# Layer-1 attention output projection recast as a seven-product block multiply, with PSUM banks and weight slots rearranged

A Trainium2 kernel in Tile, reviewed for correctness before it was run.

## The reference

~~~python
import numpy as np
import jax
import jax.numpy as jnp
def _softmax(x, axis=-1):
    return jax.nn.softmax(x, axis=axis)
def _gelu(x):
    return jax.nn.gelu(x, approximate=True)
def _silu(x):
    return jax.nn.silu(x)
def _sigmoid(x):
    return jax.nn.sigmoid(x)
def _layernorm(x, axis=-1, eps=1e-05):
    m = jnp.mean(x, axis=axis, keepdims=True)
    v = jnp.var(x, axis=axis, keepdims=True)
    return (x - m) / jnp.sqrt(v + eps)
def _scatter_add(tgt, idx, src, axis=0):
    return tgt.at[idx].add(src)
def _segment_sum(src, seg, n):
    return jax.ops.segment_sum(src, seg, n)
kernel_name = 'mk_seq_postln_d2_jaxref_r8_2a2c57'
def setup_inputs(seed: int=0):
    np.random.seed(seed)
    _w = jnp.asarray
    def _L0_attn_setup():
        import jax, jax.numpy as jnp
        import numpy as np
        B, S, H = (1, 256, 512)
        NH = 32
        Q_LORA, KV_LORA = (192, 64)
        QK_NOPE, QK_ROPE = (128, 64)
        Q_HEAD = QK_NOPE + QK_ROPE
        V_HEAD = 128
        key = jax.random.key(seed)
        ks = jax.random.split(key, 12)
        def lin(k, out_d, in_d):
            s = 1.0 / np.sqrt(in_d)
            return jax.random.uniform(k, (out_d, in_d), jnp.float32, -s, s)
        return {'hidden_size': jax.random.normal(ks[0], (B, S, H), jnp.float32), 'Wq_c': lin(ks[1], Q_LORA, H), 'bq_c': jnp.zeros((Q_LORA,), jnp.float32), 'Wq_up': lin(ks[2], NH * Q_HEAD, Q_LORA), 'bq_up': jnp.zeros((NH * Q_HEAD,), jnp.float32), 'Wkv_c': lin(ks[3], KV_LORA + QK_ROPE, H), 'bkv_c': jnp.zeros((KV_LORA + QK_ROPE,), jnp.float32), 'Wkv_up': lin(ks[4], NH * (QK_NOPE + V_HEAD), KV_LORA), 'bkv_up': jnp.zeros((NH * (QK_NOPE + V_HEAD),), jnp.float32), 'Wo': lin(ks[5], H, V_HEAD), 'bo': jnp.zeros((H,), jnp.float32)}
    _L0_attn_in = _L0_attn_setup()
    def _L0_ffn_setup():
        import jax, jax.numpy as jnp
        import numpy as np
        B, S, H, I = (4, 256, 512, 1376)
        def _dequant(wq, scale):
            return wq.astype(jnp.float32) * scale[:, None]
        key = jax.random.key(seed)
        ks = jax.random.split(key, 7)
        x = jax.random.normal(ks[0], (B, S, H), dtype=jnp.float32)
        gate_wq = jax.random.randint(ks[1], (I, H), -128, 128, dtype=jnp.int32)
        up_wq = jax.random.randint(ks[2], (I, H), -128, 128, dtype=jnp.int32)
        down_wq = jax.random.randint(ks[3], (H, I), -128, 128, dtype=jnp.int32)
        gate_scale = jax.random.uniform(ks[4], (I,), dtype=jnp.float32) * 0.01 + 0.0001
        up_scale = jax.random.uniform(ks[5], (I,), dtype=jnp.float32) * 0.01 + 0.0001
        down_scale = jax.random.uniform(ks[6], (H,), dtype=jnp.float32) * 0.01 + 0.0001
        return {'x': x, 'gate_wq': gate_wq, 'up_wq': up_wq, 'down_wq': down_wq, 'gate_scale': gate_scale, 'up_scale': up_scale, 'down_scale': down_scale}
    _L0_ffn_in = _L0_ffn_setup()
    def _L1_attn_setup():
        import jax, jax.numpy as jnp
        import numpy as np
        H = 32
        DN = 128
        DR = 64
        DV = 128
        DQ = DN + DR
        HID = 512
        NEG_INF = -1e+30
        key = jax.random.key(seed)
        k0, k1, k2, k3 = jax.random.split(key, 4)
        B, S = (4, 128)
        hidden_states = jax.random.normal(k0, (B, S, HID), dtype=jnp.float32)
        wq = jax.random.normal(k1, (HID, H * DQ), dtype=jnp.float32) * 0.02
        wkv = jax.random.normal(k2, (HID, H * (DN + DV) + DR), dtype=jnp.float32) * 0.02
        wo = jax.random.normal(k3, (H * DV, HID), dtype=jnp.float32) * 0.02
        return {'hidden_states': hidden_states, 'wq': wq, 'wkv': wkv, 'wo': wo}
    _L1_attn_in = _L1_attn_setup()
    def _L1_ffn_setup():
        import jax, jax.numpy as jnp
        import numpy as np
        import math
        E, DK, R = (8, 32, 16)
        SCALING = 16.0 / 16.0
        key = jax.random.key(seed)
        ks = jax.random.split(key, 7)
        Bt, S, Din, Dout = (4, 256, 512, 512)
        x = jax.random.normal(ks[0], (Bt, S, Din), jnp.float32)
        W = jax.random.normal(ks[1], (Dout, Din), jnp.float32) * 0.02
        b = jnp.zeros((Dout,), jnp.float32)
        Wq = jax.random.normal(ks[2], (E * DK, Din), jnp.float32) * 0.02
        Wk = jax.random.normal(ks[3], (E * DK, Din), jnp.float32) * 0.02
        A = jax.random.normal(ks[4], (E, R, Din), jnp.float32) * 0.02
        Bm = jax.random.normal(ks[5], (E, Dout, R), jnp.float32) * 0.02
        return {'x': x, 'W': W, 'b': b, 'Wq': Wq, 'Wk': Wk, 'A': A, 'Bm': Bm}
    _L1_ffn_in = _L1_ffn_setup()
    _d = {'L0_attn_hidden_size': _L0_attn_in['hidden_size'], 'L0_attn_Wq_c': _L0_attn_in['Wq_c'], 'L0_attn_bq_c': _L0_attn_in['bq_c'], 'L0_attn_Wq_up': _L0_attn_in['Wq_up'], 'L0_attn_bq_up': _L0_attn_in['bq_up'], 'L0_attn_Wkv_c': _L0_attn_in['Wkv_c'], 'L0_attn_bkv_c': _L0_attn_in['bkv_c'], 'L0_attn_Wkv_up': _L0_attn_in['Wkv_up'], 'L0_attn_bkv_up': _L0_attn_in['bkv_up'], 'L0_attn_Wo': _L0_attn_in['Wo'], 'L0_attn_bo': _L0_attn_in['bo'], 'L0_ffn_gate_wq': _L0_ffn_in['gate_wq'], 'L0_ffn_up_wq': _L0_ffn_in['up_wq'], 'L0_ffn_down_wq': _L0_ffn_in['down_wq'], 'L0_ffn_gate_scale': _L0_ffn_in['gate_scale'], 'L0_ffn_up_scale': _L0_ffn_in['up_scale'], 'L0_ffn_down_scale': _L0_ffn_in['down_scale'], 'L1_attn_wq': _L1_attn_in['wq'], 'L1_attn_wkv': _L1_attn_in['wkv'], 'L1_attn_wo': _L1_attn_in['wo'], 'L1_ffn_W': _L1_ffn_in['W'], 'L1_ffn_b': _L1_ffn_in['b'], 'L1_ffn_Wq': _L1_ffn_in['Wq'], 'L1_ffn_Wk': _L1_ffn_in['Wk'], 'L1_ffn_A': _L1_ffn_in['A'], 'L1_ffn_Bm': _L1_ffn_in['Bm']}
    _x0 = _d['L0_attn_hidden_size']
    _d['L0_attn_hidden_size'] = jax.random.normal(jax.random.fold_in(jax.random.key(seed), 1), (4, 256, 512), dtype=_x0.dtype)
    del _x0
    return _d
def reference(L0_attn_hidden_size, L0_attn_Wq_c, L0_attn_bq_c, L0_attn_Wq_up, L0_attn_bq_up, L0_attn_Wkv_c, L0_attn_bkv_c, L0_attn_Wkv_up, L0_attn_bkv_up, L0_attn_Wo, L0_attn_bo, L0_ffn_gate_wq, L0_ffn_up_wq, L0_ffn_down_wq, L0_ffn_gate_scale, L0_ffn_up_scale, L0_ffn_down_scale, L1_attn_wq, L1_attn_wkv, L1_attn_wo, L1_ffn_W, L1_ffn_b, L1_ffn_Wq, L1_ffn_Wk, L1_ffn_A, L1_ffn_Bm):
    def _L0_attn_ref(hidden_size, Wq_c, bq_c, Wq_up, bq_up, Wkv_c, bkv_c, Wkv_up, bkv_up, Wo, bo):
        import jax, jax.numpy as jnp
        import numpy as np
        B, S, H = (1, 256, 512)
        NH = 32
        Q_LORA, KV_LORA = (192, 64)
        QK_NOPE, QK_ROPE = (128, 64)
        Q_HEAD = QK_NOPE + QK_ROPE
        V_HEAD = 128
        b, s, _ = hidden_size.shape
        q_c = hidden_size @ Wq_c.T + bq_c
        q = (q_c @ Wq_up.T + bq_up).reshape(b, s, NH, Q_HEAD).transpose(0, 2, 1, 3)
        kv = hidden_size @ Wkv_c.T + bkv_c
        kv_nope, kv_rope = (kv[..., :KV_LORA], kv[..., KV_LORA:])
        kvu = (kv_nope @ Wkv_up.T + bkv_up).reshape(b, s, NH, QK_NOPE + V_HEAD).transpose(0, 2, 1, 3)
        k_nope, v = (kvu[..., :QK_NOPE], kvu[..., QK_NOPE:])
        k_rope = jnp.broadcast_to(kv_rope[:, None, :, :], (b, NH, s, QK_ROPE))
        k = jnp.concatenate([k_nope, k_rope], axis=-1)
        scores = jnp.einsum('bhqd,bhkd->bhqk', q, k) / np.sqrt(Q_HEAD)
        attn = jax.nn.softmax(scores, axis=-1)
        o = jnp.einsum('bhqk,bhkv->bhqv', attn, v)
        out = jnp.einsum('bhsv,Hv->bsH', o, Wo) + bo
        return out
    def _L0_ffn_ref(x, gate_wq, up_wq, down_wq, gate_scale, up_scale, down_scale):
        import jax, jax.numpy as jnp
        import numpy as np
        B, S, H, I = (4, 256, 512, 1376)
        def _dequant(wq, scale):
            return wq.astype(jnp.float32) * scale[:, None]
        gate_w = _dequant(gate_wq, gate_scale)
        up_w = _dequant(up_wq, up_scale)
        down_w = _dequant(down_wq, down_scale)
        gate = jax.nn.silu(jnp.einsum('bsh,ih->bsi', x, gate_w))
        up = jnp.einsum('bsh,ih->bsi', x, up_w)
        intermediate = gate * up
        return jnp.einsum('bsi,hi->bsh', intermediate, down_w)
    def _L1_attn_ref(hidden_states, wq, wkv, wo):
        import jax, jax.numpy as jnp
        import numpy as np
        H = 32
        DN = 128
        DR = 64
        DV = 128
        DQ = DN + DR
        HID = 512
        NEG_INF = -1e+30
        B, S, D = hidden_states.shape
        q = jnp.einsum('bsd,de->bse', hidden_states, wq).reshape(B, S, H, DQ)
        kv = jnp.einsum('bsd,de->bse', hidden_states, wkv)
        k = kv[..., :H * DN].reshape(B, S, H, DN)
        v = kv[..., H * DN:H * (DN + DV)].reshape(B, S, H, DV)
        scale = DQ ** (-0.5)
        scores = jnp.einsum('bqhd,bkhd->bhqk', q[..., :DN], k) * scale
        causal = jnp.tril(jnp.ones((S, S), dtype=bool))
        scores = jnp.where(causal[None, None], scores, NEG_INF)
        probs = jax.nn.softmax(scores, axis=-1)
        attn = jnp.einsum('bhqk,bkhd->bqhd', probs, v).reshape(B, S, H * DV)
        return jnp.einsum('bse,ed->bsd', attn, wo)
    def _L1_ffn_ref(x, W, b, Wq, Wk, A, Bm):
        import jax, jax.numpy as jnp
        import numpy as np
        import math
        E, DK, R = (8, 32, 16)
        SCALING = 16.0 / 16.0
        Bt, S, Din = x.shape
        result = jnp.einsum('bsi,oi->bso', x, W) + b
        q = jnp.einsum('bsi,ni->bsn', x, Wq).reshape(Bt, S, E, DK)
        k = jnp.einsum('bsi,ni->bsn', x, Wk).reshape(Bt, S, E, DK)
        scores = jnp.einsum('bsed,bsed->bse', q, k) / math.sqrt(DK)
        w = jax.nn.softmax(scores, axis=-1)
        h = jnp.einsum('bsi,eri->bser', x, A)
        combined = jnp.einsum('bse,bser,eor->bso', w, h, Bm) * SCALING
        return result + combined
    x = L0_attn_hidden_size
    x = _layernorm(x + _L0_attn_ref(x, L0_attn_Wq_c, L0_attn_bq_c, L0_attn_Wq_up, L0_attn_bq_up, L0_attn_Wkv_c, L0_attn_bkv_c, L0_attn_Wkv_up, L0_attn_bkv_up, L0_attn_Wo, L0_attn_bo), axis=-1)
    x = _layernorm(x + _L0_ffn_ref(x, L0_ffn_gate_wq, L0_ffn_up_wq, L0_ffn_down_wq, L0_ffn_gate_scale, L0_ffn_up_scale, L0_ffn_down_scale), axis=-1)
    x = _layernorm(x + _L1_attn_ref(x, L1_attn_wq, L1_attn_wkv, L1_attn_wo), axis=-1)
    x = _layernorm(x + _L1_ffn_ref(x, L1_ffn_W, L1_ffn_b, L1_ffn_Wq, L1_ffn_Wk, L1_ffn_A, L1_ffn_Bm), axis=-1)
    return x
_drawn_inputs = setup_inputs
def setup_inputs(seed=0):
    import zlib
    import numpy as np
    out = dict(_drawn_inputs(seed))
    spreads = {'L0_attn_bq_c': (0.0, 0.8),
     'L0_attn_bq_up': (0.0, 0.8),
     'L0_attn_bkv_c': (0.0, 0.1),
     'L0_attn_bkv_up': (0.0, 0.1),
     'L0_attn_bo': (0.0, 0.1),
     'L1_ffn_b': (0.0, 0.1)}
    factors = {'L1_attn_wq': 4.038,
     'L1_ffn_Wq': 8.0,
     'L1_ffn_Wk': 8.0,
     'L1_ffn_A': 4.771,
     'L1_ffn_Bm': 4.776}
    for name, (base, spread) in spreads.items():
        noise = np.random.default_rng([zlib.crc32(name.encode()), seed]).standard_normal(out[name].shape)
        drawn = base * np.exp(spread * noise) if base else spread * noise
        out[name] = jnp.asarray(drawn.astype(out[name].dtype))
    for name, factor in factors.items():
        out[name] = (out[name] * factor).astype(out[name].dtype)
    return out
~~~

## The kernel before

This version passed the check below.

~~~python
import math
from contextlib import ExitStack, contextmanager
import concourse.bass as bass
import concourse.tile as tile
from concourse import mybir
from concourse._compat import with_exitstack
from concourse.masks import make_identity
F32 = mybir.dt.float32
I32 = mybir.dt.int32
AF = mybir.ActivationFunctionType
ALU = mybir.AluOpType
AX = mybir.AxisListType
PSUM = bass.MemoryType.PSUM
P = 128
B, S, D = 4, 256, 512
N = B * S
NT = N // P
DC = D // P
NH = 32
GH = 4
NG = NH // GH
DN, DR, DV = 128, 64, 128
RQ, RKV = 192, 64
RQ2 = RQ // 2
I = 1376
IW = [min(P, I - c) for c in range(0, I, P)]
NI = len(IW)
E, DK, R = 8, 32, 16
EPS = 1e-5
NEG = -1e30
QSCALE = 1.0 / math.sqrt(DN + DR)
@with_exitstack
def tile_decoder2(ctx: ExitStack, tc: tile.TileContext, a: dict, out: bass.AP):
    nc = tc.nc
    const = ctx.enter_context(tc.tile_pool(name="const", bufs=1))
    small = ctx.enter_context(tc.tile_pool(name="small", bufs=4))
    ps = {}
    @contextmanager
    def banks(name, **bufs):
        with tc.tile_pool(name=name, bufs=1, space=PSUM) as pool:
            ps["pool"], ps["bufs"] = pool, bufs
            yield
    def bank(tag, shape=(P, 512)):
        return ps["pool"].tile(list(shape), F32, tag=tag, name=f"ps_{tag}", bufs=ps["bufs"][tag])
    def wload(tag, shape, src):
        t = wts.tile(shape, F32, tag=tag, name=f"w_{tag}")
        nc.sync.dma_start(out=t, in_=src)
        return t
    def mm(o, pairs):
        for i, (l, r) in enumerate(pairs):
            nc.tensor.matmul(o, l, r, start=(i == 0), stop=(i == len(pairs) - 1))
    ident = const.tile([P, P], F32, name="ident")
    make_identity(nc, ident)
    mask = const.tile([P, 2, P], F32, name="mask")
    nc.gpsimd.memset(mask, 0.0)
    nc.gpsimd.affine_select(
        out=mask, in_=mask, pattern=[[0, 2], [-1, P]], compare_op=ALU.is_ge,
        fill=NEG, base=0, channel_multiplier=1,
    )
    x = const.tile([P, NT, D], F32, name="x")
    xT = const.tile([P, DC, N], F32, name="xT")
    fb = const.tile([P, D], F32, name="fb")
    gsc = const.tile([P, NI], F32, name="gsc")
    usc = const.tile([P, NI], F32, name="usc")
    def layernorm(t, transposed=True):
        xt = x[:, t, :]
        st = small.tile([P, 6], F32, name="st")
        nc.vector.bn_stats(st, xt)
        mv = small.tile([P, 2], F32, name="mv")
        nc.vector.bn_aggr(mv, st)
        ve = small.tile([P, 1], F32, name="ve")
        nc.vector.tensor_scalar(ve, mv[:, 1:2], EPS, None, ALU.add)
        sd = small.tile([P, 1], F32, name="sd")
        nc.scalar.activation(sd, ve, AF.Sqrt)
        rs = small.tile([P, 1], F32, name="rs")
        nc.vector.reciprocal(rs, sd)
        nc.vector.tensor_scalar(xt, xt, mv[:, 0:1], rs, ALU.subtract, ALU.mult)
        if transposed:
            tp = bank("t", (P, DC, P))
            for d in range(DC):
                nc.tensor.transpose(tp[:, d, :], x[:, t, d * P:(d + 1) * P], ident)
            nc.vector.tensor_copy(xT[:, :, t * P:(t + 1) * P], tp)
    NP = NH // 2
    FP = 4
    LW = DR + RKV + 1
    ps0 = ExitStack()
    ps0.enter_context(banks("ps0", p=2, s=2, t=2, o=2))
    with tc.tile_pool(name="l0", bufs=1) as l0, tc.tile_pool(name="l0b", bufs=2) as l0b:
        wkn = l0.tile([P, NH, RKV + 1], F32, name="wkn")
        nc.sync.dma_start(out=wkn, in_=a["wkn"])
        wm = l0.tile([RQ2 + 1, 2, NH, LW], F32, name="wm")
        def load_qn(g):
            t = l0b.tile([P, GH, RQ + 1], F32, tag="wqn", name="wqn", bufs=3)
            nc.sync.dma_start(out=t, in_=a["wqn"][:, g * GH:(g + 1) * GH, :])
            return t
        wqc = l0.tile([P, DC, RQ], F32, name="wqc")
        wkvc = l0.tile([P, DC, DR + RKV], F32, name="wkvc")
        cb = l0.tile([P, 3], F32, name="cb")
        wvl = l0.tile([P, NP, DV], F32, name="wvl")
        bv = l0.tile([P, NH], F32, name="bv")
        wo0 = l0.tile([P, D], F32, name="wo0")
        for g in range(NG):
            wqn = load_qn(g)
            if g == 1:
                nc.sync.dma_start(out=wqc, in_=a["wqc"])
                nc.sync.dma_start(out=wkvc, in_=a["wkvc"])
                nc.sync.dma_start(out=cb[:RQ2, 0:2], in_=a["bqc"])
                nc.sync.dma_start(out=cb[:, 2:3], in_=a["bkvc"])
            if g >= 4:
                nc.sync.dma_start(out=xT[:, g - 4, :], in_=a["xT"][:, g - 4, :])
            heads = slice(g * GH, (g + 1) * GH)
            for m in range(2):
                rows_m = RQ2 + m
                pj = bank("p", (P, GH, RKV + 1))
                for hh in range(GH):
                    mm(pj[:rows_m, hh, :], [
                        (wqn[:, hh, m * RQ2:m * RQ2 + rows_m], wkn[:, g * GH + hh, :])
                    ])
                if m == 0:
                    nc.scalar.copy(wm[:rows_m, m, heads, DR:], pj[:rows_m])
                else:
                    nc.vector.tensor_copy(wm[:rows_m, m, heads, DR:], pj[:rows_m])
        nc.sync.dma_start(out=wm[:RQ2, 0, :, :DR], in_=a["wqr0"])
        nc.sync.dma_start(out=wm[:, 1, :, :DR], in_=a["wqr1"])
        nc.sync.dma_start(out=bv, in_=a["bv"])
        nc.sync.dma_start(out=wvl, in_=a["wvl"])
        nc.sync.dma_start(out=x, in_=a["x"])
        bo = l0.tile([P, D], F32, name="bo")
        nc.sync.dma_start(out=bo, in_=a["rows"][:, 0, :])
        nc.sync.dma_start(out=fb, in_=a["rows"][:, 2, :])
        nc.sync.dma_start(out=wo0, in_=a["wo0"])
        nc.sync.dma_start(out=gsc, in_=a["gsc"])
        nc.sync.dma_start(out=usc, in_=a["usc"])
        qcT = l0.tile([RQ2 + 1, 2, N], F32, name="qcT")
        kT = l0.tile([P, N], F32, name="kT")
        cN = l0.tile([P, NT, RKV], F32, name="cN")
        nc.vector.memset(qcT[RQ2:RQ2 + 1, 1, :], 1.0)
        for hf in range(2):
            cols = bass.ts(hf, 512)
            for m in range(2):
                pj = bank("p")
                mm(pj[:RQ2], [(wqc[:, c, m * RQ2:(m + 1) * RQ2], xT[:, c, cols]) for c in range(DC)])
                nc.vector.tensor_scalar(qcT[:RQ2, m, cols], pj[:RQ2], cb[:RQ2, m:m + 1], None, ALU.add)
            pj = bank("p")
            mm(pj, [(wkvc[:, c, :], xT[:, c, cols]) for c in range(DC)])
            nc.vector.tensor_scalar(kT[:, cols], pj, cb[:, 2:3], None, ALU.add)
        qh = {}
        def q_unit(h, hf):
            if h not in qh:
                qh[h] = l0b.tile([P, N], F32, tag=f"qh{h % 2}", name=f"qh{h}")
            cols = bass.ts(hf, 512)
            pj = bank("p")
            mm(pj, [
                (wm[:RQ2, 0, h, :P], qcT[:RQ2, 0, cols]),
                (wm[:, 1, h, :P], qcT[:, 1, cols]),
            ])
            nc.scalar.activation(qh[h][:, cols], pj, AF.Copy, scale=QSCALE)
        for u in [(h, hf) for h in range(2) for hf in range(2)]:
            q_unit(*u)
        beta = l0.tile([P, NT, NH], F32, name="beta")
        for t in range(NT):
            toks = bass.ts(t, P)
            pj = bank("p", (P, NH))
            mm(pj, [
                (qcT[:RQ2, 0, toks], wm[:RQ2, 0, :, P]),
                (qcT[:, 1, toks], wm[:, 1, :, P]),
            ])
            nc.scalar.activation(beta[:, t, :], pj, AF.Copy, scale=QSCALE)
        for t in range(NT):
            tp = bank("t", (P, P))
            nc.tensor.transpose(tp, kT[:, bass.ts(t, P)], ident)
            nc.vector.tensor_copy(cN[:, t, :], tp[:, DR:])
        for t in range(NT):
            nc.gpsimd.tensor_tensor(x[:, t, :], x[:, t, :], bo, ALU.add)
        bvs = l0.tile([P, 1], F32, name="bvs")
        nc.vector.tensor_reduce(bvs, bv, AX.X, ALU.add)
        oacc = l0.tile([P, N], F32, name="oacc")
        def scores0(j, b):
            keys = bass.ts(b, S)
            scs = []
            for h in (2 * j, 2 * j + 1):
                sc = bank("s", (P, 2, S))
                for qt in range(2):
                    mm(sc[:, qt, :], [(qh[h][:, bass.ts(2 * b + qt, P)], kT[:, keys])])
                scs.append(sc)
            nmx = small.tile([P, 2, 2], F32, name="nmx")
            for i, sc in enumerate(scs):
                nc.vector.tensor_reduce(nmx[:, i, :], sc, AX.X, ALU.max, negate=True)
            be = beta[:, 2 * b:2 * b + 2, 2 * j:2 * j + 2].rearrange("p t h -> p h t")
            nmb = small.tile([P, 2, 2], F32, name="nmb")
            nc.vector.tensor_tensor(nmb, nmx, be, ALU.subtract)
            bias = small.tile([P, 2, 2], F32, name="ebias")
            nc.vector.tensor_tensor(bias, nmb, be, ALU.add)
            pr = l0b.tile([P, 2, 2, S], F32, tag="pr", name="pr")
            sm = small.tile([P, 2, 2], F32, name="sm")
            for i, sc in enumerate(scs):
                for qt in range(2):
                    nc.scalar.activation(
                        pr[:, i, qt, :], sc[:, qt, :], AF.Exp, bias=bias[:, i, qt:qt + 1],
                        accum_out=sm[:, i, qt:qt + 1],
                    )
            return pr, sm
        def softmax0(pr, sm):
            rc = small.tile([P, 2, 2], F32, name="rc")
            for i in range(2):
                nc.vector.reciprocal(rc[:, i, :], sm[:, i, :])
                for qt in range(2):
                    nc.vector.tensor_scalar(
                        pr[:, i, qt, :], pr[:, i, qt, :], rc[:, i, qt:qt + 1], None, ALU.mult
                    )
            return pr
        def transposes0(pr):
            pTs = []
            for i in range(2):
                tp = bank("t", (P, 2, S))
                for kt in range(2):
                    for qt in range(2):
                        nc.tensor.transpose(
                            tp[:, kt, qt * P:(qt + 1) * P], pr[:, i, qt, kt * P:(kt + 1) * P], ident
                        )
                pT = l0b.tile([P, 2, S], F32, tag=f"pT{i}", name=f"pT{i}")
                nc.vector.tensor_copy(pT, tp)
                pTs.append(pT)
            return pTs
        pc = {}
        def output0(j, b, pTs):
            if j not in pc:
                pc[j] = l0b.tile([P, N], F32, tag="pc", name=f"pc{j}", bufs=2 * FP)
            po = bank("o", (P, S))
            for kt in range(2):
                for i in range(2):
                    nc.tensor.matmul(
                        po[i * RKV:(i + 1) * RKV, :], cN[:, 2 * b + kt, :], pTs[i][:, kt, :],
                        start=(kt == 0), stop=(kt == 1),
                    )
            nc.scalar.copy(pc[j][:, bass.ts(b, S)], po)
        def value_unit(j0, hf):
            cols = bass.ts(hf, 512)
            pj = bank("p")
            mm(pj, [(wvl[:, j, :], pc[j][:, cols]) for j in range(j0, j0 + FP)])
            if j0 == 0:
                nc.vector.tensor_scalar(oacc[:, cols], pj, bvs, None, ALU.add)
            else:
                nc.vector.tensor_tensor(oacc[:, cols], pj, oacc[:, cols], ALU.add)
        pending, flush = None, []
        for j in range(NP):
            todo = [(h, hf) for h in (2 * j + 2, 2 * j + 3) for hf in range(2)] if j + 1 < NP else []
            for b in range(B):
                pr, sm = scores0(j, b)
                if pending:
                    pTs = transposes0(pending[2])
                if todo:
                    q_unit(*todo.pop(0))
                if flush and b >= 2:
                    value_unit(*flush.pop(0))
                if pending:
                    output0(pending[0], pending[1], pTs)
                pending = (j, b, softmax0(pr, sm))
            if j % FP == FP - 1:
                flush += [(j + 1 - FP, hf) for hf in range(2)]
        output0(pending[0], pending[1], transposes0(pending[2]))
        for u in flush:
            value_unit(*u)
        for t in range(NT):
            pj = bank("p")
            mm(pj, [(oacc[:, t * P:(t + 1) * P], wo0)])
            nc.vector.tensor_tensor(x[:, t, :], pj, x[:, t, :], ALU.add)
            layernorm(t)
    wts = ctx.enter_context(tc.tile_pool(name="wts", bufs=2))
    def load_pair(tag, name, j):
        g, c0 = j // 2, (j % 2) * 2 * DN
        return wload(tag, [P, DC, 2 * DN], a[name][g, :, :, c0:c0 + 2 * DN])
    def load_v(g):
        t = wts.tile([P, DC, GH * DV], F32, tag="wc", name="w_wc", bufs=1)
        nc.sync.dma_start(out=t, in_=a["wv1"][g])
        return t
    with tc.tile_pool(name="f0", bufs=1) as f0, tc.tile_pool(name="f0b", bufs=2) as f0b:
        dsc = f0.tile([P, D], F32, name="dsc")
        nc.sync.dma_start(out=dsc, in_=a["rows"][:, 1, :])
        wd = f0.tile([P, NI, D], F32, name="wd")
        hT = [f0.tile([P, N], F32, tag=f"hT{c}", name=f"hT{c}") for c in range(NI)]
        def load_int(dst, src, w, name, shape):
            wi = f0b.tile(shape, I32, tag="wi" + name, name="wi" + name)
            nc.sync.dma_start(out=wi[:w], in_=src)
            nc.gpsimd.tensor_copy(dst, wi[:w])
        def load_gu(c):
            w, got = IW[c], []
            for name in ("wg", "wu"):
                wf = f0b.tile([P, DC, w], F32, tag=name, name=name)
                src = a[name][:, c * DC * P:c * DC * P + DC * w].rearrange("p (d i) -> p d i", d=DC)
                load_int(wf, src, P, name, [P, DC, w])
                got.append(wf)
            return got
        ahead = load_gu(0)
        for c, w in enumerate(IW):
            wg, wu = ahead
            if c + 1 < NI:
                ahead = load_gu(c + 1)
            load_int(wd[:w, c, :], a["wd"][c * P:c * P + w, :], w, "wd", [P, D])
            for hf in range(2):
                cols = bass.ts(hf, 512)
                pg = bank("p")
                mm(pg[:w], [(wg[:, d, :], xT[:, d, cols]) for d in range(DC)])
                pu = bank("s")
                mm(pu[:w], [(wu[:, d, :], xT[:, d, cols]) for d in range(DC)])
                sg = f0b.tile([P, 512], F32, name="sg")
                nc.scalar.activation(sg[:w], pg[:w], AF.Silu, scale=gsc[:w, c:c + 1])
                nc.vector.scalar_tensor_tensor(
                    hT[c][:w, cols], pu[:w], usc[:w, c:c + 1], sg[:w], ALU.mult, ALU.mult
                )
        wq, wk, wv, wo = {0: load_pair("wa", "wq1", 0)}, {0: load_pair("wb", "wk1", 0)}, {0: load_v(0)}, {}
        for t in range(NT):
            po = bank("o")
            mm(po, [(hT[c][:w, t * P:(t + 1) * P], wd[:w, c, :]) for c, w in enumerate(IW)])
            y = f0b.tile([P, D], F32, name="y")
            nc.vector.tensor_tensor(y, po, dsc, ALU.mult)
            nc.gpsimd.tensor_tensor(x[:, t, :], x[:, t, :], y, ALU.add)
            layernorm(t)
    ps0.close()
    HN = N // 2
    with banks("ps1", b0=1, b1=1, b2=1, q=1, s=2, t=1, o=1), \
            tc.tile_pool(name="l1", bufs=2) as l1, tc.tile_pool(name="l1x", bufs=1) as l1x:
        qn, kn, v, att = {}, {}, {}, {}
        def xblock(k, m):
            return xT[:, 2 * k:2 * k + 2, m * HN:(m + 1) * HN]
        def xcomb(name, l, r):
            t = l1x.tile([P, 2, HN], F32, name=name)
            nc.vector.tensor_tensor(t, l, r, ALU.subtract)
            return t
        t3 = xcomb("t3", xblock(1, 1), xblock(0, 1))
        t1 = xblock(0, 1)
        nc.vector.tensor_tensor(t1, t1, xblock(0, 0), ALU.subtract)
        t2 = xcomb("t2", xblock(1, 1), t1)
        t4 = xcomb("t4", xblock(1, 0), t2)
        right = (xblock(0, 0), t2, xblock(1, 0), t3, t1, t4, xblock(1, 1))
        def left(w, n, tag, bufs):
            l11, l12 = w[:, 0:2, 0:n], w[:, 2:4, 0:n]
            l21, l22 = w[:, 0:2, n:2 * n], w[:, 2:4, n:2 * n]
            c = l1.tile([P, 4, 2, n], F32, tag=tag, name=f"c_{tag}", bufs=bufs)
            s1, s2, s3, s4 = (c[:, i] for i in range(4))
            nc.gpsimd.tensor_tensor(s1, l21, l22, ALU.add)
            nc.gpsimd.tensor_tensor(s2, s1, l11, ALU.subtract)
            nc.gpsimd.tensor_tensor(s3, l11, l21, ALU.subtract)
            nc.gpsimd.tensor_tensor(s4, l12, s2, ALU.subtract)
            return (l11, s2, l12, s3, s1, l22, s4)
        def seven(multiply, shape, dst, scale=1.0):
            st = {}
            def tmp(name):
                t = l1.tile([P, *shape], F32, tag=name, name=name)
                st[name] = t
                return t
            def product(i, tag, first):
                if first:
                    st[tag] = bank(tag, (P, *shape))
                multiply(i, st[tag], first)
                return st[tag]
            def plus(out, acc, other):
                nc.vector.scalar_tensor_tensor(out, acc, scale, st[other], ALU.mult, ALU.add)
            return [
                lambda: nc.scalar.activation(tmp("p1"), product(0, "b0", True), AF.Copy, scale=scale),
                lambda: plus(tmp("u2"), product(1, "b1", True), "p1"),
                lambda: nc.scalar.activation(dst(0, 0), product(2, "b0", False), AF.Copy, scale=scale),
                lambda: plus(tmp("u3"), product(3, "b1", False), "p1"),
                lambda: plus(dst(1, 1), product(4, "b2", True), "u3"),
                lambda: plus(dst(1, 0), product(5, "b1", False), "p1"),
                lambda: plus(dst(0, 1), product(6, "b2", False), "u2"),
            ]
        def qk_units(j):
            if j >= NP:
                return []
            units = []
            for w, tag, store, scale in ((wq, "cq", qn, QSCALE), (wk, "ck", kn, 1.0)):
                lhs = left(w[j], DN, tag, 1)
                for n in range(2):
                    store[2 * j + n] = l1.tile([P, N], F32, tag=f"{tag}o{n}", name=f"{tag}{2 * j + n}")
                def multiply(i, acc, first, lhs=lhs):
                    for k in range(2):
                        nc.tensor.matmul(
                            acc, lhs[i][:, k, :], right[i][:, k, :],
                            start=first and k == 0, stop=k == 1, skip_group_check=True,
                        )
                def dst(n, m, store=store):
                    return store[2 * j + n][:, m * HN:(m + 1) * HN]
                units += seven(multiply, (HN,), dst, scale)
            return units
        def v_units(g):
            if g >= NG:
                return []
            n = 2 * DV
            lhs = left(wv[g], n, "cv", 1)
            v[g] = l1.tile([P, NT, GH * DV], F32, tag="v", name=f"v{g}")
            units = []
            for t0 in (0, 2):
                def multiply(i, acc, first, t0=t0):
                    for tt in range(2):
                        for k in range(2):
                            nc.tensor.matmul(
                                acc[:, tt, :], right[i][:, k, (t0 + tt) * P:(t0 + tt + 1) * P],
                                lhs[i][:, k, :], start=first and tt == 0 and k == 0,
                                stop=k == 1, skip_group_check=True,
                            )
                def dst(nn, m, t0=t0):
                    return v[g][:, 4 * m + t0:4 * m + t0 + 2, nn * n:(nn + 1) * n]
                units += seven(multiply, (2, n), dst)
            return units
        def o_unit(j, t):
            pj = bank("q")
            mm(pj, [(att[j][:, i, t * P:(t + 1) * P], wo[j][:, i, :]) for i in range(2)])
            nc.vector.tensor_tensor(x[:, t, :], pj, x[:, t, :], ALU.add)
        def scores1(h, b):
            sc = bank("s", (P, 3, P))
            q0, q1 = bass.ts(2 * b, P), bass.ts(2 * b + 1, P)
            mm(sc[:, 0, :], [(qn[h][:, q0], kn[h][:, q0])])
            mm(sc[:, 1:3, :], [(qn[h][:, q1], kn[h][:, b * S:(b + 1) * S])])
            diag = sc[:, 0:3:2, :]
            nc.vector.tensor_tensor(diag, diag, mask, ALU.add)
            nmx = small.tile([P, 2], F32, name="nmx")
            parts = (slice(0, 1), slice(1, 3))
            for qt, pt in enumerate(parts):
                nc.vector.tensor_reduce(nmx[:, qt:qt + 1], sc[:, pt, :], AX.XY, ALU.max, negate=True)
            pr = l1.tile([P, 3, P], F32, tag="pr", name="pr", bufs=3)
            sm = small.tile([P, 2], F32, name="sm")
            for qt, pt in enumerate(parts):
                nc.scalar.activation(
                    pr[:, pt, :], sc[:, pt, :], AF.Exp, bias=nmx[:, qt:qt + 1],
                    accum_out=sm[:, qt:qt + 1],
                )
            return pr, sm
        def softmax1(pr, sm):
            rc = small.tile([P, 2], F32, name="rc")
            nc.vector.reciprocal(rc, sm)
            for qt, pt in enumerate((slice(0, 1), slice(1, 3))):
                nc.vector.tensor_scalar(pr[:, pt, :], pr[:, pt, :], rc[:, qt:qt + 1], None, ALU.mult)
            return pr
        def transposes1(pr):
            tp = bank("t", (P, 3, P))
            for i in range(3):
                nc.tensor.transpose(tp[:, i, :], pr[:, i, :], ident)
            pT = l1.tile([P, 3, P], F32, tag="pT", name="pT")
            nc.vector.tensor_copy(pT, tp)
            return pT
        def output1(h, b, pT):
            j, (g, hh) = h // 2, divmod(h, GH)
            if j not in att:
                att[j] = l1.tile([P, 2, N], F32, tag="att", name=f"att{j}")
            hv = slice(hh * DV, (hh + 1) * DV)
            po = bank("o", (P, S))
            nc.tensor.matmul(po, v[g][:, 2 * b, hv], pT[:, 0:2, :], start=True, stop=False)
            nc.tensor.matmul(po[:, P:], v[g][:, 2 * b + 1, hv], pT[:, 2, :], start=False, stop=True)
            nc.scalar.copy(att[j][:, h % 2, b * S:(b + 1) * S], po)
        def merged(*lists):
            keyed = [((i + 0.5) / len(us), n, u) for n, us in enumerate(lists) for i, u in enumerate(us)]
            return [u for _, _, u in sorted(keyed, key=lambda e: e[:2])]
        for u in qk_units(0) + v_units(0):
            u()
        pending, v_todo = None, []
        for j in range(NP):
            if j + 1 < NP:
                wq[j + 1], wk[j + 1] = load_pair("wa", "wq1", j + 1), load_pair("wb", "wk1", j + 1)
            wo[j] = wload("wd", [P, 2, D], a["wo1"][j // 2, :, 2 * (j % 2):2 * (j % 2) + 2, :])
            if j % 2 == 0:
                if j // 2 + 1 < NG:
                    wv[j // 2 + 1] = load_v(j // 2 + 1)
                v_todo = v_units(j // 2 + 1)
            nv = len(v_todo) if j % 2 else len(v_todo) // 2
            o_todo = [lambda t=t: o_unit(j - 1, t) for t in range(NT)] if j else []
            todo = merged(qk_units(j + 1) + v_todo[:nv], o_todo)
            v_todo = v_todo[nv:]
            for i in range(2 * B):
                h, b = 2 * j + i // B, i % B
                now = todo[len(todo) * i // (2 * B):len(todo) * (i + 1) // (2 * B)]
                pr, sm = scores1(h, b)
                for u in now[:len(now) // 2]:
                    u()
                if pending:
                    pT = transposes1(pending[2])
                for u in now[len(now) // 2:]:
                    u()
                if pending:
                    output1(pending[0], pending[1], pT)
                pending = (h, b, softmax1(pr, sm))
        output1(pending[0], pending[1], transposes1(pending[2]))
        wf = wts.tile([P, DC, D], F32, tag="wc", name="wf", bufs=1)
        nc.sync.dma_start(out=wf, in_=a["wf"])
        wqk = wts.tile([P, DC, 2 * E * DK], F32, tag="we", name="wqk", bufs=1)
        nc.sync.dma_start(out=wqk, in_=a["wqk"])
        wA = wload("wa", [P, DC, E * R], a["wA"])
        wB = wload("wd", [P, D], a["wB"])
        for t in range(NT):
            o_unit(NP - 1, t)
            layernorm(t)
    with banks("ps2", p=2, s=2, t=2, o=2), tc.tile_pool(name="f1", bufs=2) as f1:
        iscale = 1.0 / math.sqrt(DK)
        for t in range(NT):
            cols = bass.ts(t, P)
            xts = [xT[:, d, cols] for d in range(DC)]
            pqk = bank("p", (P, 2, E * DK))
            mm(pqk, [(xts[d], wqk[:, d, :]) for d in range(DC)])
            qs = f1.tile([P, E * DK], F32, name="qs")
            nc.scalar.copy(qs, pqk[:, 0, :])
            qk = f1.tile([P, E, DK], F32, name="qk")
            nc.vector.tensor_tensor(qk.rearrange("p e d -> p (e d)"), pqk[:, 1, :], qs, ALU.mult)
            se = small.tile([P, E], F32, name="se")
            nc.vector.tensor_reduce(se, qk, AX.X, ALU.add)
            nmx = small.tile([P, 1], F32, name="nmx1")
            nc.vector.tensor_reduce(nmx, se, AX.X, ALU.max, negate=True)
            nms = small.tile([P, 1], F32, name="nms")
            nc.vector.tensor_scalar(nms, nmx, iscale, None, ALU.mult)
            we = small.tile([P, E], F32, name="we")
            sm = small.tile([P, 1], F32, name="sm1")
            nc.scalar.activation(we, se, AF.Exp, bias=nms, scale=iscale, accum_out=sm)
            rc = small.tile([P, 1], F32, name="rc1")
            nc.vector.reciprocal(rc, sm)
            wn = small.tile([P, E], F32, name="wn")
            nc.vector.tensor_scalar(wn, we, rc, None, ALU.mult)
            ph = bank("s", (P, E, R))
            mm(ph, [(xts[d], wA[:, d, :]) for d in range(DC)])
            hw = f1.tile([P, E, R], F32, name="hw")
            nc.vector.tensor_tensor(hw, ph, wn.unsqueeze(2).to_broadcast([P, E, R]), ALU.mult)
            tp = bank("t", (P, P))
            nc.tensor.transpose(tp, hw.rearrange("p e r -> p (e r)"), ident)
            hwT = f1.tile([P, P], F32, name="hwT")
            nc.vector.tensor_copy(hwT, tp)
            po = bank("o")
            mm(po, [(xts[d], wf[:, d, :]) for d in range(DC)] + [(hwT, wB)])
            nc.gpsimd.tensor_tensor(x[:, t, :], x[:, t, :], fb, ALU.add)
            nc.vector.tensor_tensor(x[:, t, :], po, x[:, t, :], ALU.add)
            layernorm(t, transposed=False)
            nc.sync.dma_start(out=out[t * P:(t + 1) * P, :], in_=x[:, t, :])
def _layouts(i):
    import numpy as np
    def chunks(w):
        return w.reshape(-1, P, w.shape[1]).transpose(1, 0, 2)
    def groups(w):
        return w.reshape(DC, P, NG, GH * DN).transpose(2, 1, 0, 3)
    def int_chunks(w):
        wt = chunks(w.T)
        return np.concatenate([wt[:, :, c * P:c * P + n].reshape(P, -1) for c, n in enumerate(IW)], axis=1)
    def columns(s):
        full = np.zeros((NI * P,), s.dtype)
        full[:I] = s
        return full.reshape(NI, P).T
    i = {k: np.asarray(v) for k, v in i.items()}
    x = i["L0_attn_hidden_size"].reshape(N, D)
    kvc = i["L0_attn_Wkv_c"]
    bkvc = i["L0_attn_bkv_c"]
    q = np.concatenate([i["L0_attn_Wq_up"], i["L0_attn_bq_up"][:, None]], axis=1)
    q = q.reshape(NH, DN + DR, RQ + 1)
    qr = q[:, DN:].transpose(2, 0, 1)
    kv = np.concatenate([i["L0_attn_Wkv_up"], i["L0_attn_bkv_up"][:, None]], axis=1)
    kv = kv.reshape(NH, DN + DV, RKV + 1)
    wkv = i["L1_attn_wkv"]
    o = {
        "x": x.reshape(NT, P, D).transpose(1, 0, 2),
        "xT": chunks(x.T),
        "wqc": chunks(i["L0_attn_Wq_c"].T),
        "bqc": i["L0_attn_bq_c"].reshape(2, RQ2).T,
        "wkvc": chunks(np.concatenate([kvc[RKV:], kvc[:RKV]], axis=0).T),
        "bkvc": np.concatenate([bkvc[RKV:], bkvc[:RKV]])[:, None],
        "wqn": q[:, :DN].transpose(1, 0, 2),
        "wqr0": qr[:RQ2],
        "wqr1": qr[RQ2:],
        "wkn": kv[:, :DN].transpose(1, 0, 2),
        "wvl": kv[:, DN:, :RKV].reshape(NH // 2, 2, DV, RKV).transpose(1, 3, 0, 2).reshape(P, NH // 2, DV),
        "bv": kv[:, DN:, RKV].T,
        "wo0": i["L0_attn_Wo"].T,
        "rows": np.broadcast_to(
            np.stack([i["L0_attn_bo"], i["L0_ffn_down_scale"], i["L1_ffn_b"]]), (P, 3, D)
        ),
        "wg": int_chunks(i["L0_ffn_gate_wq"]),
        "wu": int_chunks(i["L0_ffn_up_wq"]),
        "wd": i["L0_ffn_down_wq"].T,
        "gsc": columns(i["L0_ffn_gate_scale"]),
        "usc": columns(i["L0_ffn_up_scale"]),
        "wq1": groups(i["L1_attn_wq"].reshape(D, NH, DN + DR)[:, :, :DN]),
        "wk1": groups(wkv[:, :NH * DN]),
        "wv1": groups(wkv[:, NH * DN:NH * (DN + DV)]),
        "wo1": i["L1_attn_wo"].reshape(NG, GH, DV, D).transpose(0, 2, 1, 3),
        "wf": chunks(i["L1_ffn_W"].T),
        "wqk": chunks(np.concatenate([i["L1_ffn_Wq"], i["L1_ffn_Wk"]], axis=0).T),
        "wA": chunks(i["L1_ffn_A"].reshape(E * R, D).T),
        "wB": i["L1_ffn_Bm"].transpose(0, 2, 1).reshape(E * R, D),
    }
    return {k: np.ascontiguousarray(v) for k, v in o.items()}
def kernel(**inputs):
    import concourse.bacc as bacc
    from concourse.bass_utils import run_bass_kernel_spmd
    nc = bacc.Bacc("TRN2", target_bir_lowering=False, num_devices=1)
    arrays, args = {}, {}
    for name, v in _layouts(inputs).items():
        arrays[f"in_{name}"] = v
        args[name] = nc.dram_tensor(
            f"in_{name}", v.shape, mybir.dt.from_np(v.dtype), kind="ExternalInput"
        ).ap()
    out = nc.dram_tensor("out_0", (N, D), F32, kind="ExternalOutput").ap()
    with tile.TileContext(nc) as tc:
        tile_decoder2(tc, args, out)
    r = run_bass_kernel_spmd(nc, [arrays], core_ids=[0])
    return r.results[0]["out_0"].reshape(B, S, D)
~~~

## The change

The layer-1 output projection for each of the pairs 0 to 14 moves from eight plain two-matmul units to the Winograd seven-product scheme that already serves Q, K and V. Tokens, heads and output columns are each split in two. `combine` builds the operand sums on GpSimd, and `o_units` accumulates the products in banks `b0`, `b1` and `b2` and adds them straight into `x`. The old `q` bank becomes a second transpose bank. Space for the new operand tiles comes from single-buffered temporaries and from loading `wqk` and `fb` late into weight slots that already exist.

~~~diff
--- before.py
+++ after.py
@@ -58,9 +58,8 @@
         fill=NEG, base=0, channel_multiplier=1,
     )
     x = const.tile([P, NT, D], F32, name="x")
     xT = const.tile([P, DC, N], F32, name="xT")
-    fb = const.tile([P, D], F32, name="fb")
     gsc = const.tile([P, NI], F32, name="gsc")
     usc = const.tile([P, NI], F32, name="usc")
     def layernorm(t, transposed=True):
         xt = x[:, t, :]
@@ -126,9 +125,8 @@
         nc.sync.dma_start(out=wvl, in_=a["wvl"])
         nc.sync.dma_start(out=x, in_=a["x"])
         bo = l0.tile([P, D], F32, name="bo")
         nc.sync.dma_start(out=bo, in_=a["rows"][:, 0, :])
-        nc.sync.dma_start(out=fb, in_=a["rows"][:, 2, :])
         nc.sync.dma_start(out=wo0, in_=a["wo0"])
         nc.sync.dma_start(out=gsc, in_=a["gsc"])
         nc.sync.dma_start(out=usc, in_=a["usc"])
         qcT = l0.tile([RQ2 + 1, 2, N], F32, name="qcT")
@@ -317,9 +315,9 @@
             nc.gpsimd.tensor_tensor(x[:, t, :], x[:, t, :], y, ALU.add)
             layernorm(t)
     ps0.close()
     HN = N // 2
-    with banks("ps1", b0=1, b1=1, b2=1, q=1, s=2, t=1, o=1), \
+    with banks("ps1", b0=1, b1=1, b2=1, s=2, t=2, o=1), \
             tc.tile_pool(name="l1", bufs=2) as l1, tc.tile_pool(name="l1x", bufs=1) as l1x:
         qn, kn, v, att = {}, {}, {}, {}
         def xblock(k, m):
             return xT[:, 2 * k:2 * k + 2, m * HN:(m + 1) * HN]
@@ -345,9 +343,9 @@
             return (l11, s2, l12, s3, s1, l22, s4)
         def seven(multiply, shape, dst, scale=1.0):
             st = {}
             def tmp(name):
-                t = l1.tile([P, *shape], F32, tag=name, name=name)
+                t = l1.tile([P, *shape], F32, tag=name, name=name, bufs=1)
                 st[name] = t
                 return t
             def product(i, tag, first):
                 if first:
@@ -402,10 +400,64 @@
                 def dst(nn, m, t0=t0):
                     return v[g][:, 4 * m + t0:4 * m + t0 + 2, nn * n:(nn + 1) * n]
                 units += seven(multiply, (2, n), dst)
             return units
+        def o_units(j):
+            if j < 0:
+                return None, []
+            n, lhs, rhs, units = D // 2, [], [], []
+            def combine():
+                l11, l12, l21, l22 = (
+                    att[j][:, k, m * HN:(m + 1) * HN] for m in range(2) for k in range(2)
+                )
+                r11, r12, r21, r22 = (wo[j][:, k, m * n:(m + 1) * n] for k in range(2) for m in range(2))
+                sc = l1.tile([P, 4, HN], F32, tag="co", name="co", bufs=1)
+                s1, s2, s3, s4 = (sc[:, i] for i in range(4))
+                nc.gpsimd.tensor_tensor(s1, l21, l22, ALU.add)
+                nc.gpsimd.tensor_tensor(s2, s1, l11, ALU.subtract)
+                nc.gpsimd.tensor_tensor(s3, l11, l21, ALU.subtract)
+                nc.gpsimd.tensor_tensor(s4, l12, s2, ALU.subtract)
+                tc4 = l1.tile([P, 4, n], F32, tag="ct", name="ct", bufs=1)
+                u1, u2, u3, u4 = (tc4[:, i] for i in range(4))
+                nc.gpsimd.tensor_tensor(u1, r12, r11, ALU.subtract)
+                nc.gpsimd.tensor_tensor(u2, r22, u1, ALU.subtract)
+                nc.gpsimd.tensor_tensor(u3, r22, r12, ALU.subtract)
+                nc.gpsimd.tensor_tensor(u4, r21, u2, ALU.subtract)
+                lhs.extend((l11, s2, l12, s3, s1, l22, s4))
+                rhs.extend((r11, u2, r21, u3, u1, u4, r22))
+            for t0 in (0, 2):
+                st = {}
+                xb = [[x[:, 4 * m + t0:4 * m + t0 + 2, k * n:(k + 1) * n] for k in range(2)] for m in range(2)]
+                def product(i, tag, first, t0=t0, st=st):
+                    if first:
+                        st[tag] = bank(tag, (P, 2, n))
+                    for tt in range(2):
+                        nc.tensor.matmul(
+                            st[tag][:, tt, :], lhs[i][:, (t0 + tt) * P:(t0 + tt + 1) * P], rhs[i],
+                            start=first and tt == 0, stop=True, skip_group_check=True,
+                        )
+                    return st[tag]
+                def plus(m, k, *args, xb=xb, product=product):
+                    acc = product(*args)
+                    nc.vector.tensor_tensor(xb[m][k], acc, xb[m][k], ALU.add)
+                def first(xb=xb, product=product):
+                    p1 = l1.tile([P, 2, n], F32, tag="p1", name="p1", bufs=1)
+                    nc.scalar.copy(p1, product(0, "b0", True))
+                    for m, k in ((0, 1), (1, 1), (1, 0)):
+                        nc.gpsimd.tensor_tensor(xb[m][k], xb[m][k], p1, ALU.add)
+                steps = [
+                    first,
+                    lambda plus=plus: plus(0, 1, 1, "b1", True),
+                    lambda plus=plus: plus(0, 0, 2, "b0", False),
+                    lambda plus=plus: plus(1, 1, 3, "b1", False),
+                    lambda plus=plus: plus(1, 1, 4, "b2", True),
+                    lambda plus=plus: plus(1, 0, 5, "b1", False),
+                    lambda plus=plus: plus(0, 1, 6, "b2", False),
+                ]
+                units += steps
+            return combine, [lambda u=units[i:i + 2]: [f() for f in u] for i in range(0, len(units), 2)]
         def o_unit(j, t):
-            pj = bank("q")
+            pj = bank(f"b{t % 3}")
             mm(pj, [(att[j][:, i, t * P:(t + 1) * P], wo[j][:, i, :]) for i in range(2)])
             nc.vector.tensor_tensor(x[:, t, :], pj, x[:, t, :], ALU.add)
         def scores1(h, b):
             sc = bank("s", (P, 3, P))
@@ -447,11 +499,8 @@
             po = bank("o", (P, S))
             nc.tensor.matmul(po, v[g][:, 2 * b, hv], pT[:, 0:2, :], start=True, stop=False)
             nc.tensor.matmul(po[:, P:], v[g][:, 2 * b + 1, hv], pT[:, 2, :], start=False, stop=True)
             nc.scalar.copy(att[j][:, h % 2, b * S:(b + 1) * S], po)
-        def merged(*lists):
-            keyed = [((i + 0.5) / len(us), n, u) for n, us in enumerate(lists) for i, u in enumerate(us)]
-            return [u for _, _, u in sorted(keyed, key=lambda e: e[:2])]
         for u in qk_units(0) + v_units(0):
             u()
         pending, v_todo = None, []
         for j in range(NP):
@@ -462,13 +511,16 @@
                 if j // 2 + 1 < NG:
                     wv[j // 2 + 1] = load_v(j // 2 + 1)
                 v_todo = v_units(j // 2 + 1)
             nv = len(v_todo) if j % 2 else len(v_todo) // 2
-            o_todo = [lambda t=t: o_unit(j - 1, t) for t in range(NT)] if j else []
-            todo = merged(qk_units(j + 1) + v_todo[:nv], o_todo)
+            q_todo = qk_units(j + 1)
+            combine, o_todo = o_units(j - 1)
+            todo = q_todo[:7] + o_todo + q_todo[7:] + v_todo[:nv]
             v_todo = v_todo[nv:]
             for i in range(2 * B):
                 h, b = 2 * j + i // B, i % B
+                if i == 1 and combine:
+                    combine()
                 now = todo[len(todo) * i // (2 * B):len(todo) * (i + 1) // (2 * B)]
                 pr, sm = scores1(h, b)
                 for u in now[:len(now) // 2]:
                     u()
@@ -481,12 +533,12 @@
                 pending = (h, b, softmax1(pr, sm))
         output1(pending[0], pending[1], transposes1(pending[2]))
         wf = wts.tile([P, DC, D], F32, tag="wc", name="wf", bufs=1)
         nc.sync.dma_start(out=wf, in_=a["wf"])
-        wqk = wts.tile([P, DC, 2 * E * DK], F32, tag="we", name="wqk", bufs=1)
-        nc.sync.dma_start(out=wqk, in_=a["wqk"])
+        wqk = [wload("wb", [P, 2, 2 * E * DK], a["wqk"][:, 2 * k:2 * k + 2, :]) for k in range(2)]
         wA = wload("wa", [P, DC, E * R], a["wA"])
         wB = wload("wd", [P, D], a["wB"])
+        fb = wload("wd", [P, D], a["rows"][:, 2, :])
         for t in range(NT):
             o_unit(NP - 1, t)
             layernorm(t)
     with banks("ps2", p=2, s=2, t=2, o=2), tc.tile_pool(name="f1", bufs=2) as f1:
@@ -494,9 +546,9 @@
         for t in range(NT):
             cols = bass.ts(t, P)
             xts = [xT[:, d, cols] for d in range(DC)]
             pqk = bank("p", (P, 2, E * DK))
-            mm(pqk, [(xts[d], wqk[:, d, :]) for d in range(DC)])
+            mm(pqk, [(xts[d], wqk[d // 2][:, d % 2, :]) for d in range(DC)])
             qs = f1.tile([P, E * DK], F32, name="qs")
             nc.scalar.copy(qs, pqk[:, 0, :])
             qk = f1.tile([P, E, DK], F32, name="qk")
             nc.vector.tensor_tensor(qk.rearrange("p e d -> p (e d)"), pqk[:, 1, :], qs, ALU.mult)
~~~

## The check

The check is the build for the chip, then a run in the instruction-level simulator with its race detector on. The run must end, and the outputs must be finite and agree with the reference within bounds. The ways it can end:

A. it passes
B. a data race: two accesses to the same memory (SBUF, PSUM or DRAM) that nothing orders, a PSUM bank conflict among them
C. a semaphore race: a wait that different increments can meet, or an increment or clear that is not ordered with a wait and can change what the wait sees
D. deadlock or hang: instructions wait on each other for ever, whether the build finds the cycle, the simulator stops, or the run times out
E. NaN or inf turns up in an output or on the way
F. wrong values: finite, but they differ from the reference by more than the check allows
G. a read of memory that was never written or still holds another tile's data, or an access out of bounds
H. the build refuses the kernel: no space, an operand or instruction that the hardware rules do not allow, or a check of the builder such as low-precision accumulation
I. the chip stops the program with an error

## The review, before the run

**Algebra.** The left order is (A11, S2, A12, S3, S1, A22, S4). The right order is (B11, T2, B21, T3, T1, T4, B22), with T4 = B21 − T2.
- `b0` holds M1, then M1+A12·B21. It is added to block (0,0).
- `b1` holds S2T2, then +S3T3, then +A22T4. Its states go to (0,1), (1,1) and (1,0).
- `b2` holds S1T1, then +S4B22. Its states go to (1,1) and (0,1).
- `p1` = M1 is added to (0,1), (1,1) and (1,0).

Each block receives exactly the Winograd sum. C12, for example, gets M1+S2T2+S1T1+S4B22. The generators give `l_mk` with m outer and `r_kn` with k outer, which matches `att[:, k, tokens]` and `wo[:, k, cols]`. `x[:, 4*m+t0:4*m+t0+2, ...]` matches the lhs slice `(t0+tt)*P`.

**Accumulate bits.** `start=first and tt == 0` clears the whole bank. The `tt == 1` matmul then finds clear bits and overwrites, so no stale or NaN data is added. This is the rule in the Trainium skill, "PSUM — Partial Sum Buffer". Later products use `start=False` on set bits. `v_units` already uses this pattern with `skip_group_check=True`.

**Order of units.** `todo = q_todo[:7] + o_todo + q_todo[7:] + v_todo[:nv]` runs each group of seven to its end before the next begins. Single `b0`/`b1`/`b2` banks and single `p1`/`u2`/`u3` slots therefore suffice. Pairing 14 steps into 7 callables keeps their order.

**`combine` before use.** It runs at `i == 1`. The last `output1` of pair j−1 runs at `i == 0`, so `att[j-1]` is complete.
- With 28 units, `i == 0` and `i == 1` together take indices 0–6, which are Q only.
- At j = 14 there are 21 units, and the O units start at `i == 3`.
- At j = 15 there are 7 units. `i == 0` takes none, and `i == 1` calls `combine` first.
- At j = 0, `combine` is None and the list is empty.

**Slots.**
- `att` (2): `att[j]` is first written in trip j, after `att[j-2]` was read for the last time in trip j−1.
- `co` and `ct` (1): the previous products end one trip earlier.
- `wqk` takes two `wb` slots whose K weights were finished by j = 14. Each piece is 4096 B, the size of the slot, and `wqk[d // 2][:, d % 2, :]` indexes it correctly.

**Least trusted place.** `fb = wload("wd", ...)` comes after `wB` on a two-slot tag. `wB` takes the slot of `wo[14]`. `fb` must take the slot of `wo[15]`, which `o_unit(NP - 1, t)` still reads later in the code. The DMA has to wait for those matmuls. They need only `att[15]`, `wo[15]` and the `b` banks, and of the PSUM banks the following layernorm needs only `t`. None of them waits for `fb` or for a later sync-queue transfer. The first reader of `fb` is in the last phase, so the wait has no cycle.

**Space.** PSUM: 1+1+1+2+2+1 = 8 banks, and no `bank("q")` is left. SBUF per partition in layer 1: −2048 (`fb`), −8192 (`we`), −6144 (temporaries), +8192 (`co`), +4096 (`ct`). That is 4096 B less than the version that passed. The tags `co` and `ct` collide with no other tag, and `bufs=1` for `p1` is the same in both places.

**Engines and races.** In `o_units`, GpSimd touches only `att`, `wo`, `co`, `ct`, `p1` and `x`, all in SBUF. Each DVE add has one PSUM input. Tile sees every bank and `x` access through tile views, so reads between accumulations are ordered against the next matmul. There are no manual semaphores.

**Closures.** `xb`, `product`, `st`, `t0` and `plus` are bound as defaults. `lhs` and `rhs` are filled in place before use.

**Numerics.** All of it is fp32, and the operand sums have at most four terms. The growth in rounding matches what Q, K and V already carry.

Chances: A 88%, B 2%, C 1%, D 4%, E 1%, F 2%, G 1%, H 1%, I 0%.

Forecast: A

## The result

The version passed the check.

## An earlier try

An earlier version of this change read memory that it had not written, or went out of bounds:

~~~text
RuntimeError: Attempt to read data for sbuf tensor att0_4737 (id: 822) accessed memory that's potentially conflicting with
  - pc13_3092 (line 226, id: 506)
~~~

From that version to this one:

~~~diff
--- before.py
+++ after.py
@@ -403,25 +403,27 @@
             return units
         def o_units(j):
             if j < 0:
-                return []
-            n = D // 2
-            l11, l12, l21, l22 = (att[j][:, k, m * HN:(m + 1) * HN] for m in range(2) for k in range(2))
-            r11, r12, r21, r22 = (wo[j][:, k, m * n:(m + 1) * n] for k in range(2) for m in range(2))
-            sc = l1.tile([P, 4, HN], F32, tag="co", name="co", bufs=1)
-            s1, s2, s3, s4 = (sc[:, i] for i in range(4))
-            nc.gpsimd.tensor_tensor(s1, l21, l22, ALU.add)
-            nc.gpsimd.tensor_tensor(s2, s1, l11, ALU.subtract)
-            nc.gpsimd.tensor_tensor(s3, l11, l21, ALU.subtract)
-            nc.gpsimd.tensor_tensor(s4, l12, s2, ALU.subtract)
-            tc4 = l1.tile([P, 4, n], F32, tag="ct", name="ct", bufs=1)
-            u1, u2, u3, u4 = (tc4[:, i] for i in range(4))
-            nc.gpsimd.tensor_tensor(u1, r12, r11, ALU.subtract)
-            nc.gpsimd.tensor_tensor(u2, r22, u1, ALU.subtract)
-            nc.gpsimd.tensor_tensor(u3, r22, r12, ALU.subtract)
-            nc.gpsimd.tensor_tensor(u4, r21, u2, ALU.subtract)
-            lhs = (l11, s2, l12, s3, s1, l22, s4)
-            rhs = (r11, u2, r21, u3, u1, u4, r22)
-            units = []
+                return None, []
+            n, lhs, rhs, units = D // 2, [], [], []
+            def combine():
+                l11, l12, l21, l22 = (
+                    att[j][:, k, m * HN:(m + 1) * HN] for m in range(2) for k in range(2)
+                )
+                r11, r12, r21, r22 = (wo[j][:, k, m * n:(m + 1) * n] for k in range(2) for m in range(2))
+                sc = l1.tile([P, 4, HN], F32, tag="co", name="co", bufs=1)
+                s1, s2, s3, s4 = (sc[:, i] for i in range(4))
+                nc.gpsimd.tensor_tensor(s1, l21, l22, ALU.add)
+                nc.gpsimd.tensor_tensor(s2, s1, l11, ALU.subtract)
+                nc.gpsimd.tensor_tensor(s3, l11, l21, ALU.subtract)
+                nc.gpsimd.tensor_tensor(s4, l12, s2, ALU.subtract)
+                tc4 = l1.tile([P, 4, n], F32, tag="ct", name="ct", bufs=1)
+                u1, u2, u3, u4 = (tc4[:, i] for i in range(4))
+                nc.gpsimd.tensor_tensor(u1, r12, r11, ALU.subtract)
+                nc.gpsimd.tensor_tensor(u2, r22, u1, ALU.subtract)
+                nc.gpsimd.tensor_tensor(u3, r22, r12, ALU.subtract)
+                nc.gpsimd.tensor_tensor(u4, r21, u2, ALU.subtract)
+                lhs.extend((l11, s2, l12, s3, s1, l22, s4))
+                rhs.extend((r11, u2, r21, u3, u1, u4, r22))
             for t0 in (0, 2):
                 st = {}
                 xb = [[x[:, 4 * m + t0:4 * m + t0 + 2, k * n:(k + 1) * n] for k in range(2)] for m in range(2)]
@@ -452,7 +454,7 @@
                     lambda plus=plus: plus(0, 1, 6, "b2", False),
                 ]
                 units += steps
-            return [lambda u=units[i:i + 2]: [f() for f in u] for i in range(0, len(units), 2)]
+            return combine, [lambda u=units[i:i + 2]: [f() for f in u] for i in range(0, len(units), 2)]
         def o_unit(j, t):
             pj = bank(f"b{t % 3}")
             mm(pj, [(att[j][:, i, t * P:(t + 1) * P], wo[j][:, i, :]) for i in range(2)])
@@ -511,10 +513,13 @@
                 v_todo = v_units(j // 2 + 1)
             nv = len(v_todo) if j % 2 else len(v_todo) // 2
             q_todo = qk_units(j + 1)
-            todo = q_todo[:7] + o_units(j - 1) + q_todo[7:] + v_todo[:nv]
+            combine, o_todo = o_units(j - 1)
+            todo = q_todo[:7] + o_todo + q_todo[7:] + v_todo[:nv]
             v_todo = v_todo[nv:]
             for i in range(2 * B):
                 h, b = 2 * j + i // B, i % B
+                if i == 1 and combine:
+                    combine()
                 now = todo[len(todo) * i // (2 * B):len(todo) * (i + 1) // (2 * B)]
                 pr, sm = scores1(h, b)
                 for u in now[:len(now) // 2]:
~~~

## Why

The riskiest place is where the operand sums read `att[j-1]`, and the earlier try decides it. The attention loop runs one block late. The last `output1` of pair j−1 (its second head, b = 3) is issued in trip j at `i == 0`, through `pending`. It ends in `nc.scalar.copy(att[j][:, h % 2, b * S:(b + 1) * S], po)`.

In the earlier try, `o_units(j - 1)` issued its GpSimd sums when it was called, at the top of trip j, before that `output1`. The name `att0` in the error fixes the trip: j = 1, calling `o_units(0)`. The first sum, `nc.gpsimd.tensor_tensor(s1, l21, l22, ALU.add)`, reads `l22`, which is head 1, columns 512–1023. Columns 768–1023 of that head had not been written yet. Those bytes still belonged to `pc13` from the closed layer-0 pool, and the simulator refused the read. Tile did not make the read wait for this write, because it orders a read after writes that stand earlier in the code, and this write stood later.

In this version the sums are inside `combine`, called by `if i == 1 and combine:`. By then `i == 0` has issued the late `output1`, so the sums depend on complete data. The products must in turn follow `combine`, because `lhs` and `rhs` are empty until `lhs.extend(...)` runs. Three counts show that they do:

- **Trips 1–13:** the list holds 14 + 7 + 7 = 28 callables. Steps `i` = 0 and 1 take indices 0–6, all from `q_todo[:7]`.
- **Trip 14:** 21 callables. The projection starts at index 7, which falls in `i == 3`.
- **Trip 15:** 7 callables, all projection. `i == 0` takes 7·1//8 = 0 of them.

Trip 15 rests on the pairing `for i in range(0, len(units), 2)`. With 14 single steps, 14·1//8 = 1 step would land in `i == 0`, and `lhs[i]` would index an empty list (not run).

The second place is the shared banks and temporaries. `p1`, `u2` and `u3` now have one buffer each, as `b0`, `b1` and `b2` had before. `todo = q_todo[:7] + o_todo + q_todo[7:] + v_todo[:nv]` lets each group of seven finish before the next starts. The removed `merged` would have interleaved two groups on the same tags, so that two tiles of one tag were live at once (not run).

Inside a bank, `start=first and tt == 0` clears the accumulate bits once. The second half then overwrites, and later products add. With `start=first` alone, the second half's matmul would clear the bits of the first half, and the next product would overwrite that half instead of adding to it. The Trainium skill page "PSUM — Partial Sum Buffer" states that a clear covers the whole bank (not run here).

The third place is the late weights. On tag `wd` there are 16 `wo` tiles, then `wB`, then `fb`, over two slots, so `fb` takes the slot of `wo[15]`. In code order the waiter, the `fb` load, stands first. The holder's last uses, the matmuls in `o_unit(NP - 1, t)`, stand after it. The load waits for those matmuls, and they need nothing queued behind the load, so there is no cycle. The run ended, which agrees.

Space also fits. PSUM is 1+1+1+2+2+1 = 8 banks. In layer 1, SBUF loses 16384 B per partition and gains 12288 B.

The evidence does not isolate the bank order, the `fb` slot or the pairing, since no run left any of them out. It also does not show whether the change is faster.

## On a chip

The pass shows order and values in the simulator, not time on the chip. For each of the pairs 0 to 14, `combine` adds eight two-input GpSimd operations and the two `first` steps add six more, and the Trainium skill page "GPSIMD Engine Reference" gives such work about half the Vector engine's rate. Nothing shown says whether this delays the loop.

## The review in hindsight

The forecast was right. The deciding step was "The last `output1` of pair j−1 runs at `i == 0`, so `att[j-1]` is complete", joined to the count of which callables fall before `combine` in trips with 28, 21 and 7 units. The earlier try failed at exactly this read when the sums stood at the top of the trip.

The review argued the `fb` slot in full and called it the least trusted place. The run history points to the read of `att` instead, but the review had closed that read as well.

One step was thinner than it should have been. The review said the pairing into seven callables "keeps their order" and, separately, that in trip 15 "`i == 0` takes none". It did not say that the first causes the second, so a reader would not learn that undoing the pairing would break the last trip.

## What to carry to other kernels

When the last step of one trip is deferred into the next, find where that step is issued before adding a reader of its result. A helper that issues instructions when it is called can read too early, even if the callables it returns run late enough. When work is spread over slots by integer division, count the shortest list and the last trip too, because there the first slot can decide whether a consumer comes ahead of its producer.
